# Reordering of the per-batch step interleaving (the ORDER string) that all five engines follow in the attention and routing pipeline

A Trainium2 kernel in raw Bass, reviewed for correctness before it was run.

## The reference

~~~python
import numpy as np
import jax
import jax.numpy as jnp
def _softmax(x, axis=-1):
    return jax.nn.softmax(x, axis=axis)
def _gelu(x):
    return jax.nn.gelu(x, approximate=True)
def _silu(x):
    return jax.nn.silu(x)
def _sigmoid(x):
    return jax.nn.sigmoid(x)
def _layernorm(x, axis=-1, eps=1e-05):
    m = jnp.mean(x, axis=axis, keepdims=True)
    v = jnp.var(x, axis=axis, keepdims=True)
    return (x - m) / jnp.sqrt(v + eps)
def _scatter_add(tgt, idx, src, axis=0):
    return tgt.at[idx].add(src)
def _segment_sum(src, seg, n):
    return jax.ops.segment_sum(src, seg, n)
kernel_name = 'mk_seq_preln_d1_jaxref_r8_5037b3'
def setup_inputs(seed: int=0):
    np.random.seed(seed)
    _w = jnp.asarray
    def _L0_attn_setup():
        import jax, jax.numpy as jnp
        import numpy as np
        import math
        D_MODEL = 128
        N_HEADS = 16
        HEAD_DIM = D_MODEL // N_HEADS
        FEAT = 16
        WINDOW = 64
        EPS_NORM = 1e-06
        EPS_LIN = 1e-06
        CHUNK = 128
        def rmsnorm(x, w):
            return x * jax.lax.rsqrt(jnp.mean(x * x, axis=-1, keepdims=True) + EPS_NORM) * w
        def taylor_feature_map(x):
            d = x.shape[-1]
            iu, ju = jnp.triu_indices(d)
            scale = jnp.where(iu == ju, 0.5, 1.0 / math.sqrt(2.0)).astype(x.dtype)
            quad = x[..., iu] * x[..., ju] * scale
            ones = jnp.ones(x.shape[:-1] + (1,), dtype=x.dtype)
            return jnp.concatenate([ones, x, quad], axis=-1)
        def linear_attention_causal(q_phi, k_phi, v):
            B, T, H, F = q_phi.shape
            D = v.shape[-1]
            Nc = T // CHUNK
            qc = q_phi.reshape(B, Nc, CHUNK, H, F).transpose(1, 0, 2, 3, 4)
            kc = k_phi.reshape(B, Nc, CHUNK, H, F).transpose(1, 0, 2, 3, 4)
            vc = v.reshape(B, Nc, CHUNK, H, D).transpose(1, 0, 2, 3, 4)
            causal = jnp.tril(jnp.ones((CHUNK, CHUNK), dtype=q_phi.dtype))
            def step(carry, inp):
                kv, ksum = carry
                qb, kb, vb = inp
                A = jnp.einsum('bchf,bshf->bhcs', qb, kb) * causal
                y = jnp.einsum('bhcs,bshd->bchd', A, vb) + jnp.einsum('bchf,bhfd->bchd', qb, kv)
                z = jnp.einsum('bhcs->bch', A) + jnp.einsum('bchf,bhf->bch', qb, ksum)
                kv = kv + jnp.einsum('bshf,bshd->bhfd', kb, vb)
                ksum = ksum + kb.sum(axis=1)
                return ((kv, ksum), y / (z[..., None] + EPS_LIN))
            kv0 = jnp.zeros((B, H, F, D), dtype=q_phi.dtype)
            ks0 = jnp.zeros((B, H, F), dtype=q_phi.dtype)
            _, ys = jax.lax.scan(step, (kv0, ks0), (qc, kc, vc))
            return ys.transpose(1, 0, 2, 3, 4).reshape(B, T, H, D)
        def sliding_window_attention(q, k, v):
            B, T, H, D = q.shape
            scale = 1.0 / math.sqrt(D)
            t = jnp.arange(T)
            allowed = (t[None, :] <= t[:, None]) & (t[None, :] >= t[:, None] - WINDOW)
            scores = jnp.einsum('bqhd,bkhd->bhqk', q, k) * scale
            scores = jnp.where(allowed[None, None], scores, -jnp.inf)
            attn = jax.nn.softmax(scores, axis=-1)
            out = jnp.einsum('bhqk,bkhd->bqhd', attn, v)
            return out.reshape(B, T, H * D)
        key = jax.random.key(seed)
        ks = jax.random.split(key, 7)
        B, T = (2, 256)
        s = 0.02
        return {'x': jax.random.normal(ks[0], (B, T, D_MODEL), jnp.float32), 'norm_w': jnp.ones((D_MODEL,), jnp.float32), 'Wq': jax.random.normal(ks[1], (D_MODEL, D_MODEL), jnp.float32) * s, 'Wk': jax.random.normal(ks[2], (D_MODEL, D_MODEL), jnp.float32) * s, 'Wv': jax.random.normal(ks[3], (D_MODEL, D_MODEL), jnp.float32) * s, 'Wqf': jax.random.normal(ks[4], (HEAD_DIM, FEAT), jnp.float32) * s, 'Wkf': jax.random.normal(ks[5], (HEAD_DIM, FEAT), jnp.float32) * s, 'Wout': jax.random.normal(ks[6], (2 * D_MODEL, D_MODEL), jnp.float32) * s}
    _L0_attn_in = _L0_attn_setup()
    def _L0_ffn_setup():
        import jax, jax.numpy as jnp
        import numpy as np
        NUM_EXPERTS = 8
        TOP_K = 2
        NUM_GRIDS = 8
        INV_DENOM = 0.5
        GRID = np.linspace(-1.2, 0.2, NUM_GRIDS).astype(np.float32)
        LN_EPS = 1e-05
        def _layernorm(x, g, b):
            mu = x.mean(-1, keepdims=True)
            var = x.var(-1, keepdims=True)
            return (x - mu) * jax.lax.rsqrt(var + LN_EPS) * g + b
        def _rswaf(x, grid):
            t = jnp.tanh((x[..., None] - grid) * INV_DENOM)
            return 1.0 - t * t
        key = jax.random.key(seed)
        ks = jax.random.split(key, 8)
        B, S, H, F = (1, 256, 128, 512)
        F2 = F // 2
        E2 = NUM_EXPERTS // 2
        G = NUM_GRIDS
        s = 0.02
        return {'hidden_states': jax.random.normal(ks[0], (B, S, H), jnp.float32), 'gate_W': jax.random.normal(ks[1], (H, NUM_EXPERTS), jnp.float32) * s, 'mlp_W1': jax.random.normal(ks[2], (E2, H, F), jnp.float32) * s, 'mlp_b1': jnp.zeros((E2, F), jnp.float32), 'mlp_W2': jax.random.normal(ks[3], (E2, F, H), jnp.float32) * s, 'mlp_b2': jnp.zeros((E2, H), jnp.float32), 'kan_ln_g0': jnp.ones((E2, H), jnp.float32), 'kan_ln_b0': jnp.zeros((E2, H), jnp.float32), 'kan_sl_W0': jax.random.normal(ks[4], (E2, H * G, F2), jnp.float32) * s, 'kan_sl_b0': jnp.zeros((E2, F2), jnp.float32), 'kan_ln_g1': jnp.ones((E2, F2), jnp.float32), 'kan_ln_b1': jnp.zeros((E2, F2), jnp.float32), 'kan_sl_W1': jax.random.normal(ks[5], (E2, F2 * G, H), jnp.float32) * s, 'kan_sl_b1': jnp.zeros((E2, H), jnp.float32)}
    _L0_ffn_in = _L0_ffn_setup()
    _d = {'L0_attn_x': _L0_attn_in['x'], 'L0_attn_norm_w': _L0_attn_in['norm_w'], 'L0_attn_Wq': _L0_attn_in['Wq'], 'L0_attn_Wk': _L0_attn_in['Wk'], 'L0_attn_Wv': _L0_attn_in['Wv'], 'L0_attn_Wqf': _L0_attn_in['Wqf'], 'L0_attn_Wkf': _L0_attn_in['Wkf'], 'L0_attn_Wout': _L0_attn_in['Wout'], 'L0_ffn_gate_W': _L0_ffn_in['gate_W'], 'L0_ffn_mlp_W1': _L0_ffn_in['mlp_W1'], 'L0_ffn_mlp_b1': _L0_ffn_in['mlp_b1'], 'L0_ffn_mlp_W2': _L0_ffn_in['mlp_W2'], 'L0_ffn_mlp_b2': _L0_ffn_in['mlp_b2'], 'L0_ffn_kan_ln_g0': _L0_ffn_in['kan_ln_g0'], 'L0_ffn_kan_ln_b0': _L0_ffn_in['kan_ln_b0'], 'L0_ffn_kan_sl_W0': _L0_ffn_in['kan_sl_W0'], 'L0_ffn_kan_sl_b0': _L0_ffn_in['kan_sl_b0'], 'L0_ffn_kan_ln_g1': _L0_ffn_in['kan_ln_g1'], 'L0_ffn_kan_ln_b1': _L0_ffn_in['kan_ln_b1'], 'L0_ffn_kan_sl_W1': _L0_ffn_in['kan_sl_W1'], 'L0_ffn_kan_sl_b1': _L0_ffn_in['kan_sl_b1']}
    _x0 = _d['L0_attn_x']
    _d['L0_attn_x'] = jax.random.normal(jax.random.fold_in(jax.random.key(seed), 1), (8, 512, 128), dtype=_x0.dtype)
    del _x0
    return _d
def reference(L0_attn_x, L0_attn_norm_w, L0_attn_Wq, L0_attn_Wk, L0_attn_Wv, L0_attn_Wqf, L0_attn_Wkf, L0_attn_Wout, L0_ffn_gate_W, L0_ffn_mlp_W1, L0_ffn_mlp_b1, L0_ffn_mlp_W2, L0_ffn_mlp_b2, L0_ffn_kan_ln_g0, L0_ffn_kan_ln_b0, L0_ffn_kan_sl_W0, L0_ffn_kan_sl_b0, L0_ffn_kan_ln_g1, L0_ffn_kan_ln_b1, L0_ffn_kan_sl_W1, L0_ffn_kan_sl_b1):
    def _L0_attn_ref(x, norm_w, Wq, Wk, Wv, Wqf, Wkf, Wout):
        import jax, jax.numpy as jnp
        import numpy as np
        import math
        D_MODEL = 128
        N_HEADS = 16
        HEAD_DIM = D_MODEL // N_HEADS
        FEAT = 16
        WINDOW = 64
        EPS_NORM = 1e-06
        EPS_LIN = 1e-06
        CHUNK = 128
        def rmsnorm(x, w):
            return x * jax.lax.rsqrt(jnp.mean(x * x, axis=-1, keepdims=True) + EPS_NORM) * w
        def taylor_feature_map(x):
            d = x.shape[-1]
            iu, ju = jnp.triu_indices(d)
            scale = jnp.where(iu == ju, 0.5, 1.0 / math.sqrt(2.0)).astype(x.dtype)
            quad = x[..., iu] * x[..., ju] * scale
            ones = jnp.ones(x.shape[:-1] + (1,), dtype=x.dtype)
            return jnp.concatenate([ones, x, quad], axis=-1)
        def linear_attention_causal(q_phi, k_phi, v):
            B, T, H, F = q_phi.shape
            D = v.shape[-1]
            Nc = T // CHUNK
            qc = q_phi.reshape(B, Nc, CHUNK, H, F).transpose(1, 0, 2, 3, 4)
            kc = k_phi.reshape(B, Nc, CHUNK, H, F).transpose(1, 0, 2, 3, 4)
            vc = v.reshape(B, Nc, CHUNK, H, D).transpose(1, 0, 2, 3, 4)
            causal = jnp.tril(jnp.ones((CHUNK, CHUNK), dtype=q_phi.dtype))
            def step(carry, inp):
                kv, ksum = carry
                qb, kb, vb = inp
                A = jnp.einsum('bchf,bshf->bhcs', qb, kb) * causal
                y = jnp.einsum('bhcs,bshd->bchd', A, vb) + jnp.einsum('bchf,bhfd->bchd', qb, kv)
                z = jnp.einsum('bhcs->bch', A) + jnp.einsum('bchf,bhf->bch', qb, ksum)
                kv = kv + jnp.einsum('bshf,bshd->bhfd', kb, vb)
                ksum = ksum + kb.sum(axis=1)
                return ((kv, ksum), y / (z[..., None] + EPS_LIN))
            kv0 = jnp.zeros((B, H, F, D), dtype=q_phi.dtype)
            ks0 = jnp.zeros((B, H, F), dtype=q_phi.dtype)
            _, ys = jax.lax.scan(step, (kv0, ks0), (qc, kc, vc))
            return ys.transpose(1, 0, 2, 3, 4).reshape(B, T, H, D)
        def sliding_window_attention(q, k, v):
            B, T, H, D = q.shape
            scale = 1.0 / math.sqrt(D)
            t = jnp.arange(T)
            allowed = (t[None, :] <= t[:, None]) & (t[None, :] >= t[:, None] - WINDOW)
            scores = jnp.einsum('bqhd,bkhd->bhqk', q, k) * scale
            scores = jnp.where(allowed[None, None], scores, -jnp.inf)
            attn = jax.nn.softmax(scores, axis=-1)
            out = jnp.einsum('bhqk,bkhd->bqhd', attn, v)
            return out.reshape(B, T, H * D)
        B, T, _ = x.shape
        h = rmsnorm(x, norm_w)
        q = (h @ Wq).reshape(B, T, N_HEADS, HEAD_DIM)
        k = (h @ Wk).reshape(B, T, N_HEADS, HEAD_DIM)
        v = (h @ Wv).reshape(B, T, N_HEADS, HEAD_DIM)
        q_phi = taylor_feature_map(q @ Wqf)
        k_phi = taylor_feature_map(k @ Wkf)
        lin = linear_attention_causal(q_phi, k_phi, v).reshape(B, T, D_MODEL)
        win = sliding_window_attention(q, k, v)
        out = jnp.concatenate([lin, win], axis=-1) @ Wout
        return x + out
    def _L0_ffn_ref(hidden_states, gate_W, mlp_W1, mlp_b1, mlp_W2, mlp_b2, kan_ln_g0, kan_ln_b0, kan_sl_W0, kan_sl_b0, kan_ln_g1, kan_ln_b1, kan_sl_W1, kan_sl_b1):
        import jax, jax.numpy as jnp
        import numpy as np
        NUM_EXPERTS = 8
        TOP_K = 2
        NUM_GRIDS = 8
        INV_DENOM = 0.5
        GRID = np.linspace(-1.2, 0.2, NUM_GRIDS).astype(np.float32)
        LN_EPS = 1e-05
        def _layernorm(x, g, b):
            mu = x.mean(-1, keepdims=True)
            var = x.var(-1, keepdims=True)
            return (x - mu) * jax.lax.rsqrt(var + LN_EPS) * g + b
        def _rswaf(x, grid):
            t = jnp.tanh((x[..., None] - grid) * INV_DENOM)
            return 1.0 - t * t
        B, S, H = hidden_states.shape
        E2, _, F2 = (kan_sl_W0.shape[0], kan_sl_W0.shape[1], kan_sl_W0.shape[2])
        G = NUM_GRIDS
        x = hidden_states.reshape(-1, H)
        T = x.shape[0]
        logits = x @ gate_W
        probs = jax.nn.softmax(logits.astype(jnp.float32), axis=-1)
        rw, sel = jax.lax.top_k(probs, TOP_K)
        rw = rw / rw.sum(axis=-1, keepdims=True)
        w_full = jnp.sum(jax.nn.one_hot(sel, NUM_EXPERTS, dtype=rw.dtype) * rw[..., None], axis=1)
        w_full = w_full.astype(x.dtype)
        h = jnp.einsum('th,ehf->etf', x, mlp_W1) + mlp_b1[:, None, :]
        h = jax.nn.gelu(h, approximate=False)
        mlp_out = jnp.einsum('etf,efh->eth', h, mlp_W2) + mlp_b2[:, None, :]
        grid = jnp.asarray(GRID)
        h0 = _layernorm(x[None], kan_ln_g0[:, None, :], kan_ln_b0[:, None, :])
        basis0 = _rswaf(h0, grid).reshape(E2, T, H * G)
        z = jnp.einsum('eti,eio->eto', basis0, kan_sl_W0) + kan_sl_b0[:, None, :]
        h1 = _layernorm(z, kan_ln_g1[:, None, :], kan_ln_b1[:, None, :])
        basis1 = _rswaf(h1, grid).reshape(E2, T, F2 * G)
        kan_out = jnp.einsum('eti,eio->eto', basis1, kan_sl_W1) + kan_sl_b1[:, None, :]
        expert_out = jnp.concatenate([mlp_out, kan_out], axis=0)
        out = jnp.einsum('eth,te->th', expert_out, w_full)
        return out.reshape(B, S, H)
    x = L0_attn_x
    x = x + _L0_attn_ref(_layernorm(x, axis=-1), L0_attn_norm_w, L0_attn_Wq, L0_attn_Wk, L0_attn_Wv, L0_attn_Wqf, L0_attn_Wkf, L0_attn_Wout)
    x = x + _L0_ffn_ref(_layernorm(x, axis=-1), L0_ffn_gate_W, L0_ffn_mlp_W1, L0_ffn_mlp_b1, L0_ffn_mlp_W2, L0_ffn_mlp_b2, L0_ffn_kan_ln_g0, L0_ffn_kan_ln_b0, L0_ffn_kan_sl_W0, L0_ffn_kan_sl_b0, L0_ffn_kan_ln_g1, L0_ffn_kan_ln_b1, L0_ffn_kan_sl_W1, L0_ffn_kan_sl_b1)
    return x
_drawn_inputs = setup_inputs
def setup_inputs(seed=0):
    import zlib
    import numpy as np
    out = dict(_drawn_inputs(seed))
    spreads = {'L0_attn_norm_w': (1.0, 0.6),
     'L0_ffn_mlp_b1': (0.0, 0.8),
     'L0_ffn_mlp_b2': (0.0, 0.306),
     'L0_ffn_kan_ln_g0': (1.0, 0.6),
     'L0_ffn_kan_ln_b0': (0.0, 0.8),
     'L0_ffn_kan_sl_b0': (0.0, 0.617),
     'L0_ffn_kan_ln_g1': (1.0, 0.6),
     'L0_ffn_kan_ln_b1': (0.0, 0.8),
     'L0_ffn_kan_sl_b1': (0.0, 0.342)}
    factors = {'L0_attn_Wq': 8.0,
     'L0_attn_Wk': 8.0,
     'L0_attn_Wv': 4.728,
     'L0_attn_Wqf': 8.0,
     'L0_attn_Wkf': 8.0,
     'L0_attn_Wout': 4.883,
     'L0_ffn_mlp_W1': 4.208,
     'L0_ffn_mlp_W2': 3.801}
    for name, (base, spread) in spreads.items():
        noise = np.random.default_rng([zlib.crc32(name.encode()), seed]).standard_normal(out[name].shape)
        drawn = base * np.exp(spread * noise) if base else spread * noise
        out[name] = jnp.asarray(drawn.astype(out[name].dtype))
    for name, factor in factors.items():
        out[name] = (out[name] * factor).astype(out[name].dtype)
    return out
~~~

## The kernel before

This version passed the check below.

Parts that the change does not touch are left out, as marked.

~~~python
from contextlib import ExitStack
import concourse.bass as bass
from concourse import mybir
ALU = mybir.AluOpType
ACT = mybir.ActivationFunctionType
AX = mybir.AxisListType
F32 = mybir.dt.float32
F16 = mybir.dt.float16
BF16 = mybir.dt.bfloat16
I32 = mybir.dt.int32
P = 128
B, T, D = 8, 512, 128
H, DH, FEAT = 16, 8, 16
NT = T // P
WIN = 64
WQ = P + WIN
HG = 4
NHG = H // HG
LN_EPS, RMS_EPS, LIN_EPS = 1e-5, 1e-6, 1e-6
NEG = -1e30
E, E2 = 8, 4
F, F2, G = 512, 256, 8
TS = 512
Q4 = TS // P
SIGS = 4
STEPS = (G, 2 * G)
MROWS = 4
RECS = 4
TOK = B * T
EARLY, EARLY_BATCHES = 2, 6
TILES = 20 + EARLY
PADS = E * TOK // TS
UNROLL = 12
TURNS = -(-TILES // UNROLL)
ENTRIES = UNROLL * TURNS + 4
GRID_LO, GRID_HI = -1.2, 0.2
KR = 3 * DH
SPREAD = 5
SHIFT_ROW = SPREAD * KR
CHUNK = 16
FINE = WIN + CHUNK
COARSE = 12
FAR = COARSE * CHUNK
BIG = 61440.0
FRONT = ["hT", "q", "k", "u", "v"]
RING_STEPS = FRONT + ["max", "lin", "win", "mT", "ytr", "ycT", "out", "h2T", "logit", "rank", "total"]
SPLIT = ["q", "k", "u"]
SLOTS = 3
ORDER = """
M L L M -ytr L L M L -ycT M -out L L L M -coef2 L L +stats M +aggr P +coef L L L M L M L -h2norm P +hT -h2T L
-logit L +q L +k mT L L -store P *eload -choose W W W +u +v -rank P -total W *egather +stacks +residual W
-gapexp W W P W Y W W -weights +xload P W W W W W W P -scatter P
""".split()
def batch_steps(u, tail, front):
    series = {"L": iter([("lin", n, j, u) for n in range(NHG) for j in range(5)]),
              "M": iter([("max", n, j, u) for n in range(NHG // 2) for j in range(NT)]),
              "W": iter([("win", n, j, u) for n in range(NHG, 2 * NHG) for j in range(NT)]),
              "P": iter([("pv", n, 0, u) for n in range(2 * NHG)]),
              "Y": iter([("ytr", 0, 0, u)])}
    steps = [("begin", 0, 0, u)]
    for word in ORDER:
        if word in series:
            steps.append(next(series[word]))
        elif word == "mT":
            steps.append(("mT", 0, 0, u))
        elif word[0] == "*":
            if not front:
                steps.append((word[1:], 0, 0, u))
        elif word[0] == "-" and tail:
            steps.append(("ytr", 1, 0, u - 1) if word == "-ytr" else (word[1:], 0, 0, u - 1))
        elif word[0] == "+" and front:
            steps.append((word[1:], 0, 0, u))
    return steps
TAIL = """
eload.1 erows.0 ecopy.0 esig.0 egather.1 ytr.1 ebas.0 ycT.0 esig.1 out.0 ehid.0 ehid.1 egelu.0 egelu.1 ebas.1
efirst.3 coef2.0 h2norm.0 store.0 h2T.0 ehid.2 egelu.2 logit.0 ehid.3 egelu.3 choose.0 efirst.0 gapexp.0 rank.0
efirst.4 weights.0 scatter.0 total.0 erows.1 esig.2 efirst.2 efirst.1 erows.2 esecond.0
""".split()
PROGRAM = [step for b in range(B) for step in batch_steps(b, b > 0, b < B - 1)]
UP_TO_TAIL = len(PROGRAM)
PROGRAM += [(word[:-2], int(word[-1]), 0, B - 1) for word in TAIL]
TAIL_SLOT = 1
def numbered(job):
    jobs = {}
    for at, entry in enumerate(PROGRAM):
        if entry[0] in RING_STEPS:
            while at >= UP_TO_TAIL and job % SLOTS != TAIL_SLOT:
                job += 1
            jobs[entry] = job
            job += 1
    return jobs
JOBS = numbered(len(FRONT))
LAST_JOB = max(JOBS[entry] for entry in PROGRAM[:UP_TO_TAIL] if entry in JOBS)
def transformer_kernel(nc, x, norm_w, Wq, Wk, Wv, Wqf, Wkf, Wout, gate_W, mW1, mb1, mW2, mb2,
                       g0, b0, kW0, kb0, g1, b1, kW1, kb1, grid, out):
    with ExitStack() as ctx:
        def sb(name, shape, dt=F32):
            return ctx.enter_context(nc.sbuf_tensor(name, shape, dt))
        def sem(name):
            return ctx.enter_context(nc.semaphore(name))
        identf = sb("identf", [P, P])
        fine = sb("fine", [FINE, 2, FINE], BF16)
        coarse = sb("coarse", [COARSE, 2, FAR], BF16)
        place_fine = sb("place_fine", [FINE, P], BF16)
        place_coarse = sb("place_coarse", [COARSE, P], BF16)
        band = sb("band", [P, 2, T], F16)
        block = sb("block", [P, P])
        consts = sb("consts", [P, 5, NT])
        w_raw = sb("w_raw", [P, 3, D])
        w_n = sb("w_n", [P, 4, D])
        w_T = sb("w_T", [P, D])
        w_u = sb("w_u", [P, D])
        qf_rep = sb("qf_rep", [FEAT, H, DH])
        kf_rep = sb("kf_rep", [FEAT, H, DH])
        qf_in = sb("qf_in", [FEAT, DH])
        kf_in = sb("kf_in", [FEAT, DH])
        m_blk = sb("m_blk", [P, P])
        nw = sb("nw", [P, 1])
        zero1 = sb("zero1", [P, 1])
        wout = sb("wout", [P, 2, D])
        gate = sb("gate", [P, 8])
        ones16 = sb("ones16", [H, T], F16)
        zeros16 = sb("zeros16", [H, T], F16)
        xb = sb("xb", [P, NT, D])
        res = sb("res", [P, 2, NT, D])
        stack = [[sb(f"stack{s}{u}", [P, H * T], F16) for s in range(3)] for u in range(2)]
        vaug = sb("vaug", [P, 2, NT, H // 2, 48])
        stats = sb("stats", [P, NT, 6])
        stats2 = sb("stats2", [P, NT, 6])
        spacer = sb("spacer", [P, 1])
        mv = sb("mv", [P, NT, 2])
        mv2 = sb("mv2", [P, NT, 2])
        c1 = sb("c1", [P, 9, NT])
        c2 = sb("c2", [P, 9, NT])
        hn = sb("hn", [P, NT, D])
        hT = sb("hT", [P, T])
        hi = sb("hi", [P, 3, T], F16)
        lo = sb("lo", [P, 3, T], F16)
        maxima = sb("maxima", [P, NT, H])
        mT16 = sb("mT16", [H, T], F16)
        Pb = sb("Pb", [P, 2, 5120])
        y_sb = sb("y_sb", [P, 2, T])
        rz2 = sb("rz", [P, 2, 64])
        ycat = sb("ycat", [P, NT, 2, D])
        ycT = sb("ycT", [P, 2, T])
        h2 = sb("h2", [P, NT, D])
        n2 = sb("n2", [P, NT, D])
        h2T = sb("h2T", [P, T])
        upper = sb("upper", [P, P], BF16)
        ones_bf = sb("ones_bf", [P, P], BF16)
        prefer = sb("prefer", [P, NT, E])
        first_slot = sb("first_slot", [P, E])
        lg = sb("lg", [P, 8, NT, E])
        sc = sb("sc", [P, 12, NT])
        sel = sb("sel", [P, NT, E], BF16)
        carry = sb("carry", [P, E])
        pos = sb("pos", [P, NT, 2], I32)
        ids_f = sb("ids_f", [P, NT])
        rec = sb("rec", [P, NT, 2, 2], I32)
        tile_idx = sb("tile_idx", [1, 2, 2, ENTRIES])
        tile_idx4 = sb("tile_idx4", [1, 2, ENTRIES])
        tab_e = sb("tab_e", [1, 8, 2, E2])
        tab_i = sb("tab_i", [1, 3, 2, ENTRIES], I32)
        first_e = sb("first_e", [1, 8, 2, E2])
        first_v = sb("first_v", [1, 4, 2, EARLY])
        shift = sb("shift", [1, 2, E2])
        tab_first = sb("tab_first", [1, 3, 2, EARLY], I32)
        cnt_i = sb("cnt_i", [1, 2, 2, E2], I32)
        n_i = sb("n_i", [1, 3], I32)
        kp_raw = sb("kp_raw", [P, E2, 6])
        kp_all = sb("kp_all", [P, E2, 27])
        grid_sb = sb("grid_sb", [P, G])
        ycat_words, ycT_words = ycat[:].rearrange("p t k d -> p (t k d)"), ycT[:].rearrange("p k t -> p (k t)")
        pad_rec = ycat_words[:, 0:2 * E * TOK // P].bitcast(I32)
        zero_rows = ycat_words[:, 512:512 + TS * D // P]
        KB, BIASES = E2 * (F2 + D) // P, E2 * (F2 + 2 * D) // P
        bias_in = ycT_words[:, 0:BIASES]
        bias_rest = ycT_words[:, 64:64 + 2 * BIASES].rearrange("p (r n) -> p r n", r=2)
        bias3 = ycT_words[:, 128:128 + 3 * BIASES // 2].bitcast(BF16).rearrange("p (c n) -> p c n", c=3)
        kprm = sb("kprm", [P, RECS, 27])
        mprm = sb("mprm", [P, RECS, F // P])
        mbias = sb("mbias", [3, 2, D], BF16)
        grec = sb("grec", [P, 2, RECS, Q4, 2], I32)
        srec = sb("srec", [P, 2, RECS, Q4, 2], I32)
        zst = sb("zst", [P, Q4, 6])
        zmv = sb("zmv", [P, Q4, 2])
        zc = sb("zc", [P, 6, Q4])
        kconst = sb("kconst", [P, 3, Q4])
        space = [stack[u][m][:].bitcast(F32) for u in range(2) for m in range(3)]
        space += [Pb[:, 0, 0:4096], Pb[:, 1, 0:4096]]
        kbias = [Pb[0:3, 0, 4096 + (F2 + D) // 2 * r:4096 + (F2 + D) // 2 * (r + 1)].bitcast(BF16) for r in range(RECS)]
        kw = [space[0], space[1]]
        basis = [[space[5][:, TS * g:TS * (g + 1)] for g in range(G)],
                 [space[3][:, TS * g:TS * (g + 1)] for g in range(G)]
                 + [space[7][:, TS * (4 + g):TS * (5 + g)] for g in range(4)]
                 + [vaug[:].rearrange("p u t a c -> p (u t a c)")[:, TS * (4 + g):TS * (5 + g)] for g in range(2)]
                 + [y_sb[:, g, :] for g in range(2)]]
        sig = [space[4][:, 2048 * z:2048 * (z + 1)].rearrange("p (r n) -> p r n", r=SIGS) for z in range(2)]
        k_rows = space[2][:, 0:1024].rearrange("p (a q d) -> p a q d", a=2, q=Q4)
        m_rows = vaug[:].rearrange("p u t a c -> p (u t a c)")[:, 0:MROWS * Q4 * D].rearrange(
            "p (a q d) -> p a q d", a=MROWS, q=Q4)
        k_res, m_res = (space[2][:, 2048 * z + 1024:2048 * (z + 1)].rearrange("p (a q d) -> p a q d", a=2, q=Q4)
                        for z in range(2))
        zn = space[6][:, 0:Q4 * F2].rearrange("p (q f) -> p q f", q=Q4)
        mw = [space[2][:, 2048:3072], space[6][:, 2048:3072]]
        mxs = space[6][:, 3072:3072 + TS]
        gelu = space[7][:, 0:F // P * TS].rearrange("p (r n) -> p r n", r=F // P)
        ring = ctx.enter_context(nc.psum_tensor("ring", [P, SLOTS, 2, 512], F32))
        pv = ctx.enter_context(nc.psum_tensor("pv", [P, 2, 512], F32))
        m_banks = [ring[:, SLOTS - 1, bk, :] for bk in range(2)]
        hl_d = nc.dram_tensor("hl_d", [3, 2, P, T], F16, kind="Internal").ap()
        h2_d = nc.dram_tensor("h2_d", [TOK + TS, D], F32, kind="Internal").ap()
        n2_d = nc.dram_tensor("n2_d", [TOK + TS, D], F32, kind="Internal").ap()
        acc_d = nc.dram_tensor("acc_d", [TOK + TS, D], F32, kind="Internal").ap()
        slot_d = nc.dram_tensor("slot_d", [E * TOK + TS, 2], I32, kind="Internal").ap()
        kp_d = nc.dram_tensor("kp_d", [E2, P, 27], F32, kind="Internal").ap()
        kb0_d = nc.dram_tensor("kb0_d", [3, E2 * F2], BF16, kind="Internal").ap()
        kb1_d = nc.dram_tensor("kb1_d", [3, E2 * D], BF16, kind="Internal").ap()
        mb_d = nc.dram_tensor("mb_d", [3, E2 * D], BF16, kind="Internal").ap()
        filled = [sem(f"filled{s}") for s in range(SLOTS)]
        freed = [sem(f"freed{s}") for s in range(SLOTS)]
        w_loaded = sem("w_loaded")
        x_loaded = sem("x_loaded")
        wout_loaded = sem("wout_loaded")
        zero1_ready = sem("zero1_ready")
        stack0_zeroed, stack1_zeroed = sem("stack0_zeroed"), sem("stack1_zeroed")
        ones_column = sem("ones_column")
        pv_zeroed = sem("pv_zeroed")
        rows_ready = sem("rows_ready")
        band_mm = sem("band_mm")
        ones_ready = sem("ones_ready")
        act_prep = sem("act_prep")
        prep_mm = sem("prep_mm")
        prep_dve = sem("prep_dve")
        pool_chain = sem("pool_chain")
        dve_chain = sem("dve_chain")
        stats_ready = sem("stats_ready")
        hn_ready = sem("hn_ready")
        xres_ready = sem("xres_ready")
        hT_ready = sem("hT_ready")
        hi_ready = sem("hi_ready")
        lo_ready = sem("lo_ready")
        v_ready = sem("v_ready")
        hl_stored = sem("hl_stored")
        first_stored = [sem(f"first_stored{s}") for s in range(3)]
        stack_loaded = [sem(f"stack_loaded{u}") for u in range(2)]
        ones_loaded = [sem(f"ones_loaded{u}") for u in range(2)]
        mT_ready = sem("mT_ready")
        mrow_loaded = sem("mrow_loaded")
        pd_ready = sem("pd_ready")
        pv_done = sem("pv_done")
        y_out = [sem("y_out_dve"), sem("y_out_act")]
# ... lines 253 to 308 left out
        LEAD, LEAD_DMA, SLOTS_LEAD = 1, 16, 128
# ... lines 310 to 313 left out
        TILE_LEAD = 4
# ... lines 315 to 321 left out
        W_DMAS = 6
        STACK_DMAS = 16 * 7
        PAD_DMAS = 16 * 8
        blk = ctx.enter_context(nc.Block())
        @blk.sync
        def _(sp):
# ... lines 328 to 451 left out
            def batches():
                for s, n, j, b in PROGRAM:
                    p = b % 2
                    if s == "xload":
                        sp.wait_ge(xres_ready, batch_no(b, 1, 2))
                        sp.dma_start(xb[:], x_rows[(b + 2) % B]).then_inc(x_loaded, 16)
                    if s == "mT":
                        sp.wait_ge(mT_ready, batch_no(b, 1, 1))
                        sp.dma_start(stack[p][0][SHIFT_ROW:SHIFT_ROW + 1, :].rearrange("a (h t) -> a h t", h=H),
                                     mT16[:]).then_inc(mrow_loaded, 16)
                    if s == "stacks":
                        sp.wait_ge(pv_done, batch_no(b, 8, LEAD))
                        load_stacks(b + 1, 1 - p)
                    if s == "eload" and n == 0:
                        sp.wait_ge(first_ready, 1)
                        sp.wait_ge(slots_stored, SLOTS_LEAD + 128 * EARLY_BATCHES)
# ... lines 468 to 475 left out
                        load_records(0, 0, 0, False)
                    if s == "eload" and n == 1:
                        sp.wait_ge(pv_done, batch_no(b, 8, LEAD + 7))
                        load_mlp(0, 1)
                        load_first(0, 1)
                        load_second(0, 0)
                    if s == "store":
                        sp.wait_ge(x1_ready, batch_no(b, 1, 1))
                        sp.dma_start(out_rows[b], res[:, p]
# ... lines 485 to 523 left out
        def _(pool):
# ... lines 525 to 576 left out
            def normed():
# ... lines 578 to 581 left out
                last.then_inc(hn_ready, 1)
            def residual(u):
                for t in range(NT):
                    last = pool.tensor_scalar(res[:, u, t, :], xb[:, t, :], c1[:, 8, t:t + 1], c1[:, 1, t:t + 1],
# ... lines 586 to 588 left out
            normed()
            residual(0)
            pool.memset(zero_rows, 0.0)
            pool.memset(ones_bf[:], 1.0)
# ... lines 593 to 643 left out
            def batches():
                for s, n, j, b in PROGRAM:
                    if s == "lin" and j in (0, 2, 4):
# ... lines 647 to 654 left out
                        if j == 4:
                            own_blocks(Pb[:, n % 2, 0:4 * 1024].rearrange("p (j q) -> p j q", j=HG)[:, :, 1024 - P:])
                    if s == "coef":
                        front_coefficients(b + 1)
                        normed()
                    if s == "residual":
                        pool.wait_ge(x1_stored[1 - b % 2], (b + 1) // 2 * 16 + LEAD_DMA)
                        pool.sem_inc(pool_at, 1)
                        residual(1 - b % 2)
                    if s == "coef2":
                        pool.wait_ge(stats2_ready, batch_no(b, 1, 1))
                        coefficients(mv2, c2, ln_eps, coef2_ready)
# ... lines 667 to 671 left out
                        last.then_inc(n2_ready, 1)
                    if s == "egather":
                        pool.wait_ge(rows_stored, batch_no(EARLY_BATCHES, 32, LEAD_DMA))
                        gather(1, 0, n, TS + EARLY_BATCHES * T)
                        gather(0, 0, n, TS + EARLY_BATCHES * T)
                    if s == "scatter":
                        pool.wait_ge(rec_ready, batch_no(b, 1, 1))
                        pool.sem_inc(pool_at, 1)
# ... lines 680 to 715 left out
        def _(act):
# ... lines 717 to 724 left out
            def front(s, bf, u, job):
                wait_filled(act, job)
                src = slot(job)
                if s == "hT":
                    act.activation(hT[:], src[:, 0, :], ACT.Copy).then_inc(freed[job % SLOTS], 1)
                if s in SPLIT:
                    if s == "q" and bf > 0:
# ... lines 732 to 766 left out
            def batches():
                for s, n, j, b in PROGRAM:
                    p = b % 2
                    if s in FRONT:
                        front(s, b + 1, 1 - p, JOBS[(s, n, 0, b)])
                    if s == "mT":
                        job = JOBS[(s, n, 0, b)]
                        wait_filled(act, job)
# ... lines 775 to 798 left out
                    if s == "pv" and n % 4 == 3:
                        act.wait_ge(pv_done, batch_no(b, 8, LEAD + n + 1))
                        act.activation(y_sb[:, 1, :], pv[:, 1, :], ACT.Copy
                                       ).then_inc(y_out[1], 1)
                    if s in ("ycT", "h2T"):
                        job = JOBS[(s, n, 0, b)]
                        wait_filled(act, job)
                        if s == "ycT":
                            if b == 0:
                                act.wait_ge(pads_stored, PAD_DMAS)
                            act.activation(ycT[:], slot(job)[:], ACT.Copy).then_inc(freed[job % SLOTS], 1)
                        else:
                            act.activation(h2T[:], slot(job)[:, 0, :], ACT.Copy).then_inc(freed[job % SLOTS], 1)
                    if s == "esig":
                        if n < 2:
# ... lines 814 to 816 left out
                    if s == "egelu":
                        hidden(0, 0, [n])
                    if s == "gapexp":
                        act.wait_ge(gap_ready, batch_no(b, 1, 1))
                        act.activation(sc[:, 7, :], sc[:, 6, :], ACT.Exp).then_inc(exp_ready, 1)
# ... lines 822 to 834 left out
        def _(dve):
# ... lines 836 to 840 left out
            def norm_stats(bf):
                dve.wait_ge(x_loaded, bf * 16 + 16)
                return [dve.bn_stats(stats[:, t, :], xb[:, t, :]) for t in range(NT)][-1]
            def by_head(columns):
                return columns.rearrange("p (h d) -> p d h", d=DH)
# ... lines 846 to 854 left out
            link(norm_stats(0))
            aggregate(stats, mv).then_inc(stats_ready, 1)
            dve.wait_ge(w_loaded, 16 * W_DMAS)
            dve.tensor_copy(qf_rep[:], qf_in[:].unsqueeze(1).to_broadcast([FEAT, H, DH]))
# ... lines 859 to 913 left out
            ROUTE = 16
# ... lines 915 to 998 left out
            def batches():
                for s, n, j, b in PROGRAM:
# ... lines 1001 to 1003 left out
                    if s == "max":
# ... lines 1005 to 1007 left out
                        dve.tensor_reduce(
                            maxima[:, c, 2 * HG * n:2 * HG * (n + 1)].rearrange("p (k j) -> p k j", j=HG),
                            slot(job).rearrange("p k (j q) -> p k j q", j=HG),
                            AX.X, ALU.max).then_inc(freed[job % SLOTS], 1)
                    if s == "stats":
                        link(norm_stats(b + 1))
                    if s == "aggr":
                        aggregate(stats, mv).then_inc(stats_ready, 1)
                    if s == "pv" and n % 4 == 1:
                        dve.wait_ge(pv_done, batch_no(b, 8, LEAD + n + 1))
                        dve.tensor_copy(y_sb[:, 0, :], pv[:, 0, :]).then_inc(y_out[0], 1)
                    if s == "ytr":
                        if n == 0 and b == 0:
                            dve.wait_ge(pads_stored, PAD_DMAS)
# ... lines 1022 to 1043 left out
                    if s == "out":
# ... lines 1045 to 1053 left out
                        aggregate(stats2, mv2).then_inc(stats2_ready, 1)
                    if s == "h2norm":
                        dve.wait_ge(coef2_ready, batch_no(b, 1, 1))
                        dve.wait_ge(rows_stored, batch_no(b, 32, LEAD_DMA))
# ... lines 1058 to 1060 left out
                        last.then_inc(h2_ready, 1)
                    if s == "logit":
                        job = JOBS[(s, n, 0, b)]
                        wait_filled(dve, job)
                        logit = slot(job)[:, 0, 0:NT * E].rearrange("p (t e) -> p t e", e=E)
                        dve.tensor_copy(lg[:, 0], logit).then_inc(freed[job % SLOTS], 1)
                        dve.wait_ge(freed[job % SLOTS], fill_no(job))
                    if s == "choose":
                        def over_e(row):
                            return sc[:, row, :].unsqueeze(2).to_broadcast([P, NT, E])
# ... lines 1071 to 1081 left out
                        dve.tensor_tensor(sc[:, 6, :], sc[:, 1, :], sc[:, 0, :], ALU.subtract).then_inc(gap_ready, 1)
                    if s == "rank":
                        job = JOBS[(s, n, 0, b)]
                        wait_filled(dve, job)
# ... lines 1086 to 1088 left out
                        dve.wait_ge(freed[job % SLOTS], fill_no(job))
                    if s == "weights":
                        dve.wait_ge(exp_ready, batch_no(b, 1, 1))
                        dve.wait_ge(slots_stored, batch_no(b, 128, SLOTS_LEAD))
# ... lines 1093 to 1103 left out
                        assert step[0] == ROUTE, step[0]
                    if s == "total":
                        job = JOBS[(s, n, 0, b)]
                        wait_filled(dve, job)
# ... lines 1108 to 1112 left out
            batches()
            total_job = JOBS[("total", 0, 0, B - 1)]
            dve.wait_ge(freed[total_job % SLOTS], fill_no(total_job))
            link(dve.tensor_tensor(tab_e[:, 0].rearrange("a k e -> a (k e)"), carry[0:1, :], first_slot[0:1, :],
# ... lines 1117 to 1193 left out
        def _(pe):
# ... lines 1195 to 1216 left out
            def front(s, bf, job, hT_job):
                if s == "hT":
                    pe.wait_ge(hn_ready, bf + 1)
                if s == "q":
                    pe.wait_ge(freed[hT_job % SLOTS], fill_no(hT_job))
                wait_freed(pe, job)
                dst = slot(job)
                if s == "hT":
                    for t in range(NT):
                        mm = pe.transpose(dst[:, 0, P * t:P * (t + 1)], hn[:, t, :], identf[:])
                if s in SPLIT:
                    w = {"q": w_n[:, 0, :], "k": w_n[:, 1, :], "u": w_u[:]}[s]
                    mm = pe.matmul(dst[:, 0, :], w, hT[:], start=True, stop=True)
                if s == "v":
                    for t in range(NT):
                        mm = pe.matmul(dst[:, 0, P * t:P * (t + 1)], hT[:, P * t:P * (t + 1)], w_n[:, 2, :],
                                       start=True, stop=True)
                mm.then_inc(filled[job % SLOTS], 1)
            for s in FRONT:
                front(s, 0, FRONT.index(s), FRONT.index("hT"))
            pe.wait_ge(pv_zeroed, 1)
            pe.wait_ge(wout_loaded, 32)
# ... lines 1239 to 1327 left out
            def batches():
                for s, n, j, b in PROGRAM:
                    p = b % 2
                    sq, sk, su = (stack[p][m][:].rearrange("r (h t) -> r h t", h=H) for m in range(3))
                    if s in FRONT:
                        front(s, b + 1, JOBS[(s, n, 0, b)], JOBS[("hT", 0, 0, b)])
                    if s == "begin":
                        if b < 2:
                            pe.wait_ge(ones_loaded[p], 16)
                        pe.wait_ge(stack_loaded[p], (b // 2 + 1) * STACK_DMAS)
                    if s == "max":
# ... lines 1339 to 1349 left out
                        mm.then_inc(filled[job % SLOTS], 1)
                    if s == "mT":
                        job = JOBS[(s, n, 0, b)]
                        wait_freed(pe, job)
# ... lines 1354 to 1434 left out
                    if s == "esecond":
                        mlp_second(0, 0)
                    if s == "ytr":
                        job = JOBS[(s, n, 0, b)]
                        wait_freed(pe, job)
# ... lines 1440 to 1444 left out
                        mm.then_inc(filled[job % SLOTS], 1)
                    if s == "ycT":
                        job = JOBS[(s, n, 0, b)]
                        wait_freed(pe, job)
                        y_job = JOBS[("ytr", 1, 0, b)]
                        pe.wait_ge(freed[y_job % SLOTS], fill_no(y_job))
                        for kind in range(2):
# ... lines 1452 to 1455 left out
                    if s == "out":
                        job = JOBS[(s, n, 0, b)]
                        wait_freed(pe, job)
                        c_job = JOBS[("ycT", 0, 0, b)]
                        pe.wait_ge(freed[c_job % SLOTS], fill_no(c_job))
                        for t in range(NT):
                            for kind in range(2):
                                mm = pe.matmul(slot(job)[:, 0, P * t:P * (t + 1)], ycT[:, kind, P * t:P * (t + 1)],
                                               wout[:, kind, :], start=(kind == 0), stop=(kind == 1))
                        mm.then_inc(filled[job % SLOTS], 1)
                    if s == "h2T":
                        job = JOBS[(s, n, 0, b)]
                        wait_freed(pe, job)
# ... lines 1469 to 1471 left out
                        mm.then_inc(filled[job % SLOTS], 1)
                    if s == "logit":
                        job = JOBS[(s, n, 0, b)]
                        wait_freed(pe, job)
                        t_job = JOBS[("h2T", 0, 0, b)]
                        pe.wait_ge(freed[t_job % SLOTS], fill_no(t_job))
                        for t in range(NT):
                            mm = pe.matmul(slot(job)[:, 0, 8 * t:8 * (t + 1)], h2T[:, P * t:P * (t + 1)], gate[:],
                                           start=True, stop=True)
                        mm.then_inc(filled[job % SLOTS], 1)
                    if s == "rank":
                        job = JOBS[(s, n, 0, b)]
                        wait_freed(pe, job)
# ... lines 1485 to 1489 left out
                        mm.then_inc(filled[job % SLOTS], 1)
                    if s == "total":
                        job = JOBS[(s, n, 0, b)]
                        wait_freed(pe, job)
# ... lines 1494 to 1519 left out
def kernel(**inputs):
# ... lines 1521 to 1529 left out
    for name in names:
        a = np.ascontiguousarray(inputs[name])
        arrays[name] = a
        args.append(nc.dram_tensor(name, a.shape, mybir.dt.from_np(a.dtype), kind="ExternalInput").ap())
    arrays["grid"] = np.linspace(GRID_LO, GRID_HI, G).astype(np.float32)
    args.append(nc.dram_tensor("grid", (G,), F32, kind="ExternalInput").ap())
    args.append(nc.dram_tensor("result", (B, T, D), F32, kind="ExternalOutput").ap())
# ... lines 1537 to 1539 left out
~~~

## The change

The change rewrites the static order in which one batch's linear-attention, max, window and PV steps are interleaved with the previous batch's tail and the next batch's front. Linear and max steps now alternate from the start, so that ScalarE and VectorE evacuate ring slots in parallel. The next batch's statistics, projections and stack loads move earlier, and the routing tail is spread through the window phase. The set of steps, the engine code and the ring numbering scheme stay as they were.

~~~diff
--- before.py
+++ after.py
@@ -46,11 +46,11 @@
 RING_STEPS = FRONT + ["max", "lin", "win", "mT", "ytr", "ycT", "out", "h2T", "logit", "rank", "total"]
 SPLIT = ["q", "k", "u"]
 SLOTS = 3
 ORDER = """
-M L L M -ytr L L M L -ycT M -out L L L M -coef2 L L +stats M +aggr P +coef L L L M L M L -h2norm P +hT -h2T L
--logit L +q L +k mT L L -store P *eload -choose W W W +u +v -rank P -total W *egather +stacks +residual W
--gapexp W W P W Y W W -weights +xload P W W W W W W P -scatter P
+L M L M L M L M L M L M +stats +aggr +coef L -ytr L L P L M -ycT M L -out -coef2 +hT -h2norm mT L L L P L L +q
++k +u L +v -store -h2T L L L +stacks +residual P *eload W -logit W W W P W -choose W W +xload P -rank -gapexp W
+W W W *egather P W W -weights W W P -scatter W Y P -total
 """.split()
 def batch_steps(u, tail, front):
     series = {"L": iter([("lin", n, j, u) for n in range(NHG) for j in range(5)]),
               "M": iter([("max", n, j, u) for n in range(NHG // 2) for j in range(NT)]),
~~~

## The check

The check is the build for the chip, then a run in the instruction-level simulator with its race detector on. The run must end, and the outputs must be finite and agree with the reference within bounds. The ways it can end:

A. it passes
B. a data race: two accesses to the same memory (SBUF, PSUM or DRAM) that nothing orders, a PSUM bank conflict among them
C. a semaphore race: a wait that different increments can meet, or an increment or clear that is not ordered with a wait and can change what the wait sees
D. deadlock or hang: instructions wait on each other for ever, whether the build finds the cycle, the simulator stops, or the run times out
E. NaN or inf turns up in an output or on the way
F. wrong values: finite, but they differ from the reference by more than the check allows
G. a read of memory that was never written or still holds another tile's data, or an access out of bounds
H. the build refuses the kernel: no space, an operand or instruction that the hardware rules do not allow, or a check of the builder such as low-precision accumulation
I. the chip stops the program with an error

## The review, before the run

**Step counts.** The new ORDER has 20 L, 8 M, 16 W, 8 P and one Y, so no iterator runs out and no step is lost. The multiset of ring steps is unchanged, so `LAST_JOB` and the tail's slot rule still hold.

**Deadlock.** All engines walk the same PROGRAM. A cycle needs a step that waits on a later one, so each producer must still precede its consumer.
- `Pb[:, n % 2]` reuse is safe. P0 comes after L9 and before L11, the first step of n=2. P1 comes after L14 and before L16. P2 precedes W1, P3 precedes W5, P4 precedes W9 and P5 precedes W13.
- Each P follows its own inputs. For example, P5 comes after W11 and needs W5 to W8.
- `mT` follows all eight M, and every W follows `mT`. The old order also had lin steps after `mT`, so the shift-row write beside lin reads is not new.
- The front order is stats, aggr, coef, hT, q, k, u, v, stacks, residual, xload. `-store` precedes `+residual`, which waits on `x1_stored`.
- The routing order is h2norm, h2T, logit, choose, rank, gapexp, weights, scatter, total. TAIL already runs total after weights, so `assert step[0] == ROUTE` should be unaffected.
- `+stats +aggr` are now adjacent. The prologue issues `link(norm_stats(0))` and `aggregate` the same way.
- `*eload` and `*egather` in batch 7 wait on work from programs 5 and 6, which lies earlier.

**PSUM `pv`.** Bank 0 is evacuated at n=1 and n=5, bank 1 at n=3 and n=7. The P order is unchanged, so bank reuse does not depend on the edit.

**`y_sb`, the least trusted place.** It is single-buffered across the linear and window halves.
- VectorE writes `y_sb[:, 0, :]` under `if s == "pv" and n % 4 == 1`, at n=1 (linear) and again at n=5 (window).
- ScalarE writes `y_sb[:, 1, :]` at n=3 and n=7.
- Y, which is `("ytr", 0, 0, u)`, is the TensorE transpose of the linear half. It must read after n=3 and before n=5 overwrites the first half.

The only wait in the n=5 copy's own step is `dve.wait_ge(pv_done, batch_no(b, 8, LEAD + n + 1))`. In the old order Y stood between P4 and P5 ("W W P W Y W W -weights +xload P"). TensorE therefore finished the transposes before PV n=5 completed, and `pv_done` covered the write-after-read.

The new order ends "`*egather P W W -weights W W P -scatter W Y P -total`". The three P there are n=5, 6 and 7, so Y now falls between n=6 and n=7.
- VectorE's n=5 copy is released two PV steps before TensorE reaches Y. Nothing makes it wait for the transposes.
- In the other direction, Y should need only the first `y_out[0]` increment of the batch (2b+1), not the n=5 one (2b+2).
- Between P5 and Y the ring jobs are W12 to W16. VectorE shows no window step, so `wait_freed` at Y points to a ScalarE consumer. PV n=6 uses bank 1 and `y_out[1]`.
- In batch 0 there is no weights or scatter step that could add an indirect edge.

The n=5 write and the Y read of `y_sb[:, 0, :]` are therefore unordered. On the likely timing the first eight linear heads are also replaced by window heads, so values would be wrong too. The race is present in batch 0, before any output comparison. `y_sb[:, 1, :]` is safe because Y still precedes n=7. The `-ytr` step is safe because it precedes the next batch's n=1 copy.

**Residual doubt.** The PE `ytr` waits are not shown. If they or the detector order the read after the n=5 copy, the failure becomes wrong values.

**Other.** Shapes, dtypes and operand rules are untouched. The stale contents are finite, so NaN is unlikely.

Chances: A 6%, B 68%, C 3%, D 4%, E 1%, F 16%, G 1%, H 1%, I 0%.

Forecast: B

## The result

The version failed with a data race.

~~~text
RaceCondition: Single-core race (core 0)
READ(y_sb) without proper synchronization with prior op WRITE(y_sb) which is DVE instruction #82, but this READ is only synchronized with DVE instructions through #81.
Prior Instruction I-8956 : DVE TensorCopy wait:S[pv_done]>=7 out=[dt.float32@y_sb_set:[[1024, 128], [1, 512]]] in=[dt.float32@pv_set:[[1024, 128], [1, 512]]]  update:S[y_out_dve]++1
Current Instruction I-12976 :  PE Matmult wait:S[y_out_dve]>=2 out=[dt.float32@ring_set+1024:[[3072, 128], [1, 128]]] in=[dt.float32@identf_set:[[128, 128], [1, 128]], dt.float32@y_sb_set:[[1024, 128], [1, 128]]] start_tensor_calc=True stop_tensor_calc=True is_transpose=True tile_size=(128, 128) tile_position=(0, 0) 
~~~

## The repair

A later version passed the same check. Against the failing version:

~~~diff
--- before.py
+++ after.py
@@ -41,21 +41,21 @@
 FINE = WIN + CHUNK
 COARSE = 12
 FAR = COARSE * CHUNK
 BIG = 61440.0
 FRONT = ["hT", "q", "k", "u", "v"]
 RING_STEPS = FRONT + ["max", "lin", "win", "mT", "ytr", "ycT", "out", "h2T", "logit", "rank", "total"]
 SPLIT = ["q", "k", "u"]
 SLOTS = 3
 ORDER = """
-L M L M L M L M L M L M +stats +aggr +coef L -ytr L L P L M -ycT M L -out -coef2 +hT -h2norm mT L L L P L L +q
-+k +u L +v -store -h2T L L L +stacks +residual P *eload W -logit W W W P W -choose W W +xload P -rank -gapexp W
-W W W *egather P W W -weights W W P -scatter W Y P -total
+L M L M L M L M L L +stats +aggr +coef L -ytr L P L L M -ycT L M -out L -coef2 +hT L M +q L -h2norm L P -h2T M L
+-logit mT L -store L L P -choose L +residual +k W +u -gapexp W W P -rank -weights W +xload W W W P *eload W
+*egather +stacks W Y W W P W W W W P W +v P -total -scatter
 """.split()
 def batch_steps(u, tail, front):
     series = {"L": iter([("lin", n, j, u) for n in range(NHG) for j in range(5)]),
               "M": iter([("max", n, j, u) for n in range(NHG // 2) for j in range(NT)]),
               "W": iter([("win", n, j, u) for n in range(NHG, 2 * NHG) for j in range(NT)]),
               "P": iter([("pv", n, 0, u) for n in range(2 * NHG)]),
               "Y": iter([("ytr", 0, 0, u)])}
     steps = [("begin", 0, 0, u)]
     for word in ORDER:
~~~

## Why

**The fault.** `y_sb` has one buffer that both attention halves of a batch share. VectorE writes `y_sb[:, 0, :]` under `if s == "pv" and n % 4 == 1`, so at n=1 (linear) and again at n=5 (window). `Y` in `ORDER` expands to `("ytr", 0, 0, u)`, the TensorE transposes of the linear half. They must run after the n=3 copy and must finish before the n=5 copy overwrites the first half.

The printed guard on that copy is `dve.wait_ge(pv_done, batch_no(b, 8, LEAD + n + 1))`. It waits for PV steps and never mentions the transposes. It protects them only if `Y` stands before the n=5 `P` in TensorE's program.

Counting the `P` words from 0 gives the position of `Y`:

- Old order: `W W P W Y W W -weights +xload P`. The first `P` there is n=4 and the last is n=5, so `Y` lies between them.
- Failing order: the third line is `W W W *egather P W W -weights W W P -scatter W Y P -total`. Its `P` words are n=5, 6 and 7, so `Y` lies between n=6 and n=7.

**How the message arises.** The prior instruction is a VectorE TensorCopy of `pv` bank 0 that waits for `pv_done` at 7. With `LEAD` = 1 that is 1 + 5 + 1, the n=5 copy of batch 0. The copy was free to run once PV n=5 had finished. TensorE still had five window steps and PV n=6 to issue before `Y`.

The current instruction is a transpose of the first 128 columns of `y_sb[:, 0, :]`. It waits for `y_out_dve` at 2. The detector says this wait does not cover the n=5 copy. Each copy adds one to the semaphore, so the n=1 copy should supply the value 2 and the n=5 copy the value 3, with one increment made earlier. The line with that earlier increment is left out, so this count is an inference.

The read is therefore ordered after the linear copy, and nothing orders it against the window copy. The detector recorded the write first. A stronger wait in the transpose would remove the message, but the transpose would then read window heads as linear ones. The missing edge is that the n=5 copy must wait for the transposes.

**The repair.** The decisive words are `+stacks W Y W W P` in the third line of the new `ORDER`. The last `P` in the line above (`W W W P *eload W`) is n=4, and the `P` after `Y W W` is n=5. TensorE now issues the transposes before PV n=5. The PSUM page says matmuls complete in program order, and a transpose is a matmul, so `pv_done` at 7, taken to be raised by the PV matmul itself (that line is left out), again implies that they are finished. This cures the fault: the overwrite is held back by an existing wait, and the data read are the linear ones.

The other moves play no part in this race, among them the L and M pattern, `+stacks`, `+residual`, `+v`, the routing tail, `*eload` and `*egather`. A smaller repair would keep the failing order and put `Y` before its `*egather P`, after the `+xload P` that is n=4. Not run.

**Not settled.** It is not shown through which path TensorE is ordered with VectorE up to #81, nor whether the failing order hides another fault that the check would have met later. Batches after 0 have the same gap in the printed lines, but the run stopped at the first report.

## On a chip

It could do harm on a chip: the n=5 copy can overwrite the first half of `y_sb` before TensorE reads it, and the transposes would then see window results in place of the linear ones held there. This rests on the code, where no printed wait holds the copy back until the transposes are done, and on the Trainium skill's architecture overview, which says the engines run in parallel and that unsynchronised access to the same memory is a real hazard; no chip run is shown.

## The review in hindsight

The review was right on letter, buffer, write and batch. The deciding step was numbering the `P` words: "The three P there are n=5, 6 and 7, so Y now falls between n=6 and n=7". Before that it had asked which wait protected the old position and seen that `pv_done` did so by program order.

Two details were loose. It said `Y` should need the increment "2b+1", but the tool prints a wait for 2 in batch 0, so the count runs one higher; the line that would show this is left out above. It also said the copy is released "two PV steps before TensorE reaches Y". The release comes when n=5 completes, so only PV n=6 and five window steps lie between. Neither changes the argument.

## What to carry to other kernels

When a static schedule is reordered, list every single-buffered tile that is written twice per trip, and check by counting steps that each reader of the first value stands between the two writes. A wait on a neighbouring step's semaphore can protect a reader because the reader stands earlier in the same engine's program, and moving the reader past that step then removes that protection without touching a wait. Check the overwrite's wait as well as the reader's: here the transpose waited for its data, but nothing made the next write wait for the transpose.
